# A change to a kernel

A Trainium2 kernel in raw Bass. Each change is traced through the code before it is run; then its result is given, and at the end why.

## The inputs

The reference program's inputs, by name, type and shape:

~~~text
L0_attn_a_x: float32 [4, 1024, 128]
L0_attn_a_W_kv_down: float32 [128, 128]
L0_attn_a_W_k_up: float32 [128, 128]
L0_attn_a_W_v_up: float32 [128, 128]
L0_attn_a_W_q: float32 [128, 128]
L0_attn_a_W_q_rope: float32 [128, 32]
L0_attn_a_W_k_rope: float32 [128, 32]
L0_attn_a_W_o: float32 [128, 128]
L0_attn_b_Wq: float32 [128, 128]
L0_attn_b_Wk: float32 [128, 128]
L0_attn_b_Wv: float32 [128, 128]
L0_ffn_router_w: float32 [8, 128]
L0_ffn_w1: float32 [8, 128, 512]
L0_ffn_b1: float32 [8, 512]
L0_ffn_w2: float32 [8, 512, 128]
L0_ffn_b2: float32 [8, 128]
~~~

## The kernel

This version passes the check below. Parts that the changes do not touch are left out, as marked.

~~~python
from contextlib import ExitStack
import concourse.bass as bass
from concourse import mybir
F32 = mybir.dt.float32
BF16 = mybir.dt.bfloat16
F32R = mybir.dt.float32r
I32, U32 = mybir.dt.int32, mybir.dt.uint32
ALU = mybir.AluOpType
ACT = mybir.ActivationFunctionType
AX = mybir.AxisListType
P = 128
B, T, D = 4, 1024, 128
NC = T // P
HALF = 512
NHALF = T // HALF
CPH = HALF // P
HD = 8
GH = 4
NG = D // HD // GH
STEPS = B * NG
DR = 32
NE, HID = 8, 512
# ... lines 23 to 27 left out
R = 2 * NE
# ... lines 29 to 31 left out
PRIME = 2
# ... lines 33 to 36 left out
def mk_program(nc, x_in, w_kv_down, w_k_up, w_v_up, w_q, w_q_rope, w_k_rope, w_o, wq_b, wk_b, wv_b,
               router_w, w1, b1, w2, b2, cos2, sin2, out):
    ctx = ExitStack()
    with ctx:
# ... lines 41 to 46 left out
        def sem(name, primed=True):
            names[0] += 1
            if primed and spare_sems:
                made = spare_sems.pop()
            else:
                made = ctx.enter_context(nc.semaphore(f"{name}_{names[0]}"))
            (fresh if primed else bare).append(made)
            return made
        def prime(e):
            for made in over:
                e.sem_clear(made)
            for made in fresh:
                e.sem_inc(made, PRIME)
            spare_sems.extend(ended)
            ended[:] = over
            over[:] = fresh
            fresh.clear()
        s_passed = sem("passed", False)
        s_primed = sem("primed", False)
        def passed(e):
            e.sem_inc(s_passed, 1)
        x_sb = sb("x_sb", [P, B * NC, D])
        ident = sb("ident", [P, P])
# ... lines 70 to 72 left out
        wa = sb("wa", [P, 5, D])
# ... lines 74 to 84 left out
        y_all = v_all
# ... lines 86 to 100 left out
        def of_phase():
            own = ExitStack()
            names[0] += 1
            tag = names[0]
            return (lambda name, shape, dt=F32: own.enter_context(nc.sbuf_tensor(f"{name}_{tag}", shape, dt))), own.close
        bank = [pb(f"bank{i}") for i in range(4)]
        wide = [pb(f"wide{i}_2") for i in range(2)]
        qk_dram = nc.dram_tensor("qk_parts", [2, 3, B, P, T], BF16, kind="Internal").ap()
        xn_dram = [nc.dram_tensor(f"xn_rows{h}", [2 * T, D], F32, kind="Internal").ap() for h in range(2)]
        acc_dram = [nc.dram_tensor(f"acc_rows{h}", [2 * T, D], F32, kind="Internal").ap() for h in range(2)]
        split_dram = nc.dram_tensor("qk_split", [2, 2, B, P, T], F32, kind="Internal").ap()
        rope_dram = nc.dram_tensor("rope_split", [2, B, 2 * DR, T], F32, kind="Internal").ap()
        def load():
            s_ld, s_b2, s_c, s_t = sem("loaded"), sem("b2_loaded"), sem("consts"), sem("turned")
            s_i = sem("ints")
            n_loads = 21
            with nc.Block() as block:
                @block.sync
                def _(e):
                    prime(e)
                    e.dma_start(x_sb[:, :, :], x_in.rearrange("b (c p) d -> p (b c) d", p=P)).then_inc(s_ld, 16)
                    for n, w in enumerate((w_q, w_kv_down, w_k_up, w_v_up, w_o)):
                        e.dma_start(wa[:, n, :], w).then_inc(s_ld, 16)
                    h = DR // 2
                    for n, w in ((0, w_q_rope), (2, w_k_rope)):
                        e.dma_start(wr[:, n, :], w).then_inc(s_ld, 16)
                        e.dma_start(wr[:, n + 1, 0:h], w[:, h:DR]).then_inc(s_ld, 16)
                        e.dma_start(wr[:, n + 1, h:DR], w[:, 0:h]).then_inc(s_ld, 16)
                    for n, w in enumerate((wq_b, wk_b, wv_b)):
                        e.dma_start(wbn[:, n, :], w).then_inc(s_ld, 16)
                    for n in range(2):
                        e.dma_start(cs[n * DR:(n + 1) * DR, :], cos2).then_inc(s_ld, 16)
                        e.dma_start(cs[(2 + n) * DR:(3 + n) * DR, :], sin2).then_inc(s_ld, 16)
                    e.dma_start(b1n[:, :], b1.rearrange("e (k p) -> (e k) p", p=P)).then_inc(s_ld, 16)
                    e.dma_start(rwn[:, :], router_w).then_inc(s_ld, 16)
                    e.wait_ge(s_c, PRIME + 5)
                    for n in range(2 * NC):
                        e.dma_start(b2blk[n * NE:(n + 1) * NE, n % 4, :], b2).then_inc(s_b2, 16)
                    e.wait_ge(s_ld, PRIME + 16 * n_loads)
                    e.wait_ge(s_b2, PRIME + 16 * 2 * NC)
                @block.gpsimd
                def _(e):
# ... lines 143 to 172 left out
                def _(e):
                    e.wait_ge(s_c, PRIME + 7)
                    e.wait_ge(s_ld, PRIME + 16 * n_loads)
                    for n in range(3):
                        e.transpose(bank[0][:, n * D:(n + 1) * D], wbn[:, n, :], ident[:, :])
                    e.transpose(bank[1][:, 0:NE * KH], b1n[:, :], ident[0:NE * KH, 0:NE * KH])
                    e.transpose(bank[1][:, 64:64 + NE], rwn[:, :], ident[0:NE, 0:NE]).then_inc(s_t, 1)
                @block.vector
                def _(e):
# ... lines 182 to 216 left out
        class Norm:
            def __init__(self, buf):
                self.xn_buf = [buf(f"xn{i}", [P, NC, D]) for i in range(2)]
                self.xnT_buf = [buf(f"xnT{i}", [P, T]) for i in range(2)]
                self.stats, self.lnv = buf("stats", [P, B * NC, 6]), buf("lnv", [P, 5, B * NC])
                self.var, self.std = sem("ln_var"), sem("ln_std")
                self.xn, self.tr, self.ev = sem("ln_xn"), sem("ln_tr"), sem("ln_ev")
                self.ch = sem("ln_chain")
# ... lines 225 to 247 left out
            def vector(self, e, b, par):
                e.wait_ge(self.tr, PRIME + (b - 1) * NHALF)
                for c in range(NC):
                    at = bass.ds(b * NC + c, 1)
                    ins = e.tensor_scalar(self.xn_buf[par][:, c, :], x_sb[:, at, :].rearrange("p o d -> p (o d)"),
                                          self.lnv[:, 2, at], self.lnv[:, 0, at], ALU.subtract, ALU.mult)
                    if c % CPH == CPH - 1:
                        ins.then_inc(self.xn, 1)
            def tensor(self, e, b, par):
                for h in range(NHALF):
                    e.wait_ge(self.ev, PRIME + (b - 1) * NHALF + h + 1)
                    e.wait_ge(self.xn, PRIME + b * NHALF + h + 1)
                    for c in range(CPH):
                        ins = e.transpose(bank[h][:, c * P:(c + 1) * P], self.xn_buf[par][:, h * CPH + c, :], ident[:, :])
                    ins.then_inc(self.tr, 1)
# ... lines 263 to 268 left out
        def project(latent, ahead_of):
            buf, give_back = of_phase()
            ln = Norm(buf)
            two = range(2)
# ... lines 273 to 277 left out
            s_mm, s_hi, s_r1, s_mid, s_lo = sem("proj"), sem("hi"), sem("resid"), sem("mid"), sem("lo")
# ... lines 279 to 286 left out
            with nc.Block() as block:
                @block.tensor
                def _(e):
                    ln.tensor(e, 0, 0)
                    def body(b, par, ahead):
# ... lines 292 to 309 left out
                        for h in range(NHALF):
                            if latent:
                                e.wait_ge(s_rt, PRIME + (b - 1) * NHALF + h + 1)
                                cols = slice(h * HALF, (h + 1) * HALF)
                                for sw in range(2):
                                    at = 2 * sw * DR
                                    e.matmul(wide[1][at:at + DR, cols], wr[:, sw, :], xnT[:, cols], start=True, stop=True,
                                             tile_position=(0, at), skip_group_check=True).then_inc(s_rp, 1)
                                    e.matmul(wide[1][at + DR:at + 2 * DR, cols], wr[:, 2 + sw, :], kin[:, cols], start=True, stop=True,
                                             tile_position=(0, at + DR), skip_group_check=True).then_inc(s_rp, 1)
# ... lines 320 to 328 left out
                def _(e):
# ... lines 330 to 366 left out
                def _(e):
# ... lines 368 to 397 left out
                def _(e):
                    ahead_of.ones(e)
                    def body(b, par, ahead):
                        for n in range(NQ if not latent else 0):
                            t, h = divmod(n, NHALF)
                            cols = slice(h * HALF, (h + 1) * HALF)
                            e.wait_ge(s_mid, PRIME + b * NQ + n + 1)
                            e.tensor_tensor(parts[par][:, t, 2, cols], resid[:, n, :], parts[par][:, t, 1, cols],
                                            ALU.subtract).then_inc(s_lo, 1)
                    batches(e, body)
                @block.sync
                def _(e):
# ... lines 410 to 433 left out
        class CausalStacks:
            NBUF = 3
            def __init__(self, buf):
                self.q, self.k = [], []
                self.s_one = sem("causal_ones", False)
                self.s_in = [[sem(f"causal_stack{i}{J}", False) for J in range(NHALF)] for i in range(self.NBUF)]
                self.grow(buf)
# ... lines 441 to 451 left out
            def load(self, e, s):
# ... lines 453 to 456 left out
                for J in range(NHALF):
                    cols = slice(J * HALF, (J + 1) * HALF)
                    for n, (of_q, of_k) in enumerate(RPAIRS):
                        for dst, t, part in ((self.q[at][:, J], 0, of_q), (self.k[at][:, :, cols], 1, of_k)):
                            rows = split_dram[t, part, b].rearrange("(g d j) t -> g d j t", g=NG, j=GH)
                            e.dma_start(dst[NROWR + n * HD:NROWR + (n + 1) * HD, :, :].bitcast(F32),
                                        rows[g, :, :, cols]).then_inc(self.s_in[at][J], 16)
                            if self.is_new(s):
                                src = rope_dram[part, b, t * DR:(t + 1) * DR, cols].rearrange("r (o x) -> r o x", o=1)
                                e.dma_start(dst[n * DR:(n + 1) * DR, :, :].bitcast(F32),
                                            src.broadcast_to([DR, GH, HALF])).then_inc(self.s_in[at][J], 16)
        def attend_causal(stacks, results):
            scale = float((HD + DR) ** -0.5)
            LEAD, NBUF = 27, stacks.NBUF
            FIRST, SECOND = 8, 16
            NP = FIRST + SECOND
            LAST = STEPS * NP
# ... lines 474 to 480 left out
            s_oev, s_ot, s_y, s_ych = sem("o_ev"), sem("o_turned"), sem("y"), sem("y_chain")
            s_vz, s_vs, s_cut = sem("v_init"), sem("v_stage"), sem("future_cut")
            buf, give_back = of_phase()
            of_stack, leave_stack = of_phase()
# ... lines 485 to 487 left out
            pT = buf("pT", [P, NPB, HALF])
            mx = [buf(f"mx{i}", [P, GH * CPH]) for i in range(2)]
            mx2 = [buf(f"mx2{i}", [P, 2, GH * CPH]) for i in range(2)]
            nmp = [buf(f"nmp{i}", [2 * GH * CPH, P], F32R) for i in range(2)]
            o_sb = buf("o_sb", [P, HALF])
# ... lines 493 to 499 stand in the diff
            def begins(H):
                return H // 2 * NP + H % 2 * FIRST
            def half_of(t):
                s, n = divmod(t, NP)
# ... lines 504 to 532 left out
            with nc.Block() as block:
                @block.tensor
                def _(e):
# ... lines 536 to 540 left out
                    def score(w, side):
# ... lines 542 to 547 left out
                        return e.matmul(wide[w % 2][:, col:col + width], q_st[at][0:KS, G % 2, j, c * P:(c + 1) * P],
                                        k_st[at][0:KS, j, kh * HALF:kh * HALF + width], start=not diag, stop=True,
                                        skip_group_check=True)
# ... lines 551 to 554 left out
                    def weigh(quad, half):
                        for i in range(GH):
# ... lines 557 to 560 left out
                            ins = e.matmul(bank[2 + J][32 * j:32 * (j + 1), qs], vst[s % 2][:, kc, j, :], pT[:, u % NPB, qs],
                                           start=(kc == 0 and half == 0), stop=(kc == (J + 1) * CPH - 1 and half == 1),
                                           tile_position=(0, 32 * j), skip_group_check=True)
# ... lines 564 to 566 left out
                    for t in range(-LEAD, LAST + 10):
# ... lines 568 to 594 left out
                        if w == LAST + 2:
                            e.wait_ge(s_m2, PRIME + 2 * STEPS)
                            e.wait_ge(s_sf, LAST - 1)
                            turn_max(LAST).then_inc(s_s, 1)
                        if 0 <= t - 3 < LAST and t % 2:
# ... lines 600 to 602 left out
                            if (t - 3) % NP == 0:
                                e.wait_ge(s_vs, PRIME + (t - 3) // NP + 1)
                            if t - 3 == begins(half_of(t - 3)) and half_of(t - 3) >= 2:
                                e.wait_ge(s_y, PRIME + half_of(t - 3) - 1)
# ... lines 607 to 610 left out
                        if t - 3 in ends:
                            H = ends[t - 3]
                            e.wait_ge(s_oev, PRIME + H + 1)
                            for c in range(CPH):
                                ins = e.transpose(bank[2 + H % 2][:, c * P:(c + 1) * P], o_sb[:, c * P:(c + 1) * P], ident[:, :])
                            ins.then_inc(s_ot, 1)
# ... lines 617 to 623 stand in the diff
                @block.vector
                def _(e):
                    def keep_max(w):
# ... lines 627 to 629 left out
                        e.tensor_copy(nmp[G % 2][:, :], wide[w % 2][0:2 * GH * CPH, col:col + P]).then_inc(s_m, 1)
                    steps = in_turn(join.vector(e), routed.vector(e))
                    for t in range(-LEAD, LAST + 10):
                        w = t + LEAD
                        if w < LAST:
# ... lines 635 to 647 left out
                        if w == LAST + 2:
                            e.wait_ge(s_s, LAST + 1)
                            keep_max(LAST)
                        if t - 4 in ends:
                            H = ends[t - 4]
                            e.wait_ge(s_ot, PRIME + H + 1)
                            if H >= 1:
                                e.wait_ge(s_y, PRIME + H)
# ... lines 656 to 667 left out
                def _(e):
                    steps = in_turn(join.scalar(e), routed.scalar(e))
                    for t in range(-LEAD, LAST + 10):
                        if 0 <= t < LAST:
                            for u in (2 * t, 2 * t + 1):
                                q0 = unit(u)[4]
                                e.wait_ge(s_st, PRIME + u + 1)
                                if u >= NPB:
                                    e.wait_ge(s_pv, PRIME + (u // GH - 1) * GH)
                                e.activation(pT[:, u % NPB, q0:HALF], bank[u % 2][:, q0:HALF], ACT.Exp, scale=scale).then_inc(s_p, 1)
                        if t - 1 in ends:
                            H = ends[t - 1]
                            e.wait_ge(s_pv, PRIME + 2 * begins(H + 1))
                            if H >= 1:
                                e.wait_ge(s_ot, PRIME + H)
                            e.activation(o_sb[:, :], bank[2 + H % 2][:, :], ACT.Copy).then_inc(s_oev, 1)
                        if t == BEGIN:
                            e.wait_ge(s_st, PRIME + 2 * NP * (STEPS - 1))
                        if t >= BEGIN:
                            next(steps, None)
                    drain(steps)
                @block.gpsimd
                def _(e):
# ... lines 691 to 696 left out
                    for n, v in enumerate(vst):
                        e.memset(v[:, :, :, HD:HD + 1], 1.0).then_inc(s_vz, 1)
                        e.wait_ge(s_vz, PRIME + n + 3)
# ... lines 700 to 706 stand in the diff
                            e.wait_ge(s_p, PRIME + (quad + 1) * GH)
                            tiles = pT[:, quad * GH % NPB:quad * GH % NPB + GH, q0:q0 + P]
                            e.affine_select(out=tiles, in_=tiles, compare_op=ALU.is_ge, fill=0.0, base=0,
# ... lines 710 to 723 left out
                        if t - 4 in ends:
                            H = ends[t - 4]
                            if H % 2 and H // 2 + 2 < STEPS:
                                s = H // 2 + 2
                                e.wait_ge(s_pv, PRIME + 2 * begins(H + 1))
                                e.tensor_copy(vst[s % 2][:, :, :, 0:HD],
                                              v_all[:, s // NG, s % NG, :, :].rearrange("p c (j d) -> p c j d", j=GH)).then_inc(s_vs, 1)
                @block.sync
                def _(e):
                    prime(e)
                    stacks.load(e, 1)
                    e.wait_ge(s_row[1], 16)
                    stacks.load(e, 2)
                    for s in range(STEPS - NBUF):
                        e.wait_ge(s_st, PRIME + 2 * NP * (s + 1))
                        stacks.load(e, s + NBUF)
                    for i in range(2):
                        e.wait_ge(s_row[i], STEPS * 16)
                    for b in range(2):
                        e.wait_ge(routed.xn, PRIME + 2 * (b + 1))
                        e.dma_start(xn_dram[0][b * T:(b + 1) * T, :].rearrange("(c p) d -> p c d", p=P), routed.xn_buf[b][:, :, :]
                                    ).then_inc(s_rows, 16)
                    e.wait_ge(s_rows, PRIME + 32)
            give_back()
            return routed
        class PlainStacks:
            NBUF = 3
            def __init__(self, buf):
                self.q = [buf(f"q_st{i}", [P, 2, T], BF16) for i in range(self.NBUF)]
                self.k = [buf(f"k_st{i}", [P, 2, T], BF16) for i in range(self.NBUF)]
                self.s_one = sem("plain_ones", False)
                self.s_in = [sem(f"plain_stack{i}", False) for i in range(self.NBUF)]
# ... lines 756 to 762 left out
            def head_rows(self, dst, t, s, r):
                rows = qk_dram[t].rearrange("n b (g d j) t -> n (b g) d j t", g=NG, j=GH)
# ... lines 765 to 779 left out
            def load(self, e, s):
                if s < self.NBUF:
                    e.wait_ge(self.s_one, 2 * s + 2)
                for t, stack in ((0, self.q), (1, self.k)):
                    for r in range(2):
                        for dst, src in self.head_rows(stack[s % self.NBUF], t, s, r):
                            e.dma_start(dst, src).then_inc(self.s_in[s % self.NBUF], 16)
        def attend_plain(stacks, results):
            scale = float(HD ** -0.5)
            LEAD, NP, NBUF = 26, 16, stacks.NBUF
            LAST = 2 * STEPS * NP
# ... lines 791 to 797 left out
            s_oev, s_ot, s_y, s_ych = sem("o_ev"), sem("o_turned"), sem("y"), sem("y_chain")
            s_vz, s_vs = sem("v_init"), sem("v_stage")
            buf, give_back = of_phase()
# ... lines 801 to 803 left out
            mx = [buf(f"mx{i}", [P, 2, GH, CPH]) for i in range(2)]
            mxw = [buf(f"mxw{i}", [P, GH, CPH]) for i in range(2)]
            mxr = buf("mxr", [P, GH, CPH])
# ... lines 807 to 813 stand in the diff
            rsum = buf("rsum", [P, CPH, GH, 1])
            def half_of(t):
                return t // NP
            def unit(u):
                s, within = divmod(u, 2 * NP * 2)
                J, within = divmod(within, NP * 2)
                kc, i = divmod(within, GH)
                return s, J, kc, HEADS[i]
            def score_at(w):
                G, n = divmod(w, NP)
# ... lines 824 to 834 left out
            with nc.Block() as block:
                @block.tensor
                def _(e):
                    def t_score(u):
                        s, J, kc, j = unit(u)
                        r, jj, at = j // 2, j % 2, s % NBUF
                        e.matmul(bank[u % 2][:, :], k_st[at][64 * r:64 * r + KROW, jj, kc * P:(kc + 1) * P],
                                 q_st[at][64 * r:64 * r + KROW, jj, J * HALF:(J + 1) * HALF],
                                 start=True, stop=True, tile_position=(64 * r, 0)).then_inc(s_st, 1)
# ... lines 844 to 849 left out
                    def weigh(quad, half):
                        for i in range(GH):
# ... lines 852 to 854 left out
                            ins = e.matmul(bank[2 + J][32 * j:32 * (j + 1), qs], vst[s % 2][:, kc, j, :], pT[:, u % NPB, qs],
                                           start=(kc == 0 and half == 0), stop=(kc == NC - 1 and half == 1),
                                           tile_position=(0, 32 * j), skip_group_check=True)
# ... lines 858 to 860 left out
                    for t in range(-LEAD, LAST + 8):
# ... lines 862 to 883 left out
                        if 0 <= t - 2 < LAST:
                            quad, half = divmod(t - 2, 2)
# ... lines 886 to 911 left out
                def _(e):
# ... lines 913 to 943 left out
                def _(e):
# ... lines 945 to 968 left out
                def _(e):
# ... lines 970 to 999 left out
                def _(e):
                    prime(e)
                    stacks.load(e, 1)
                    stacks.load(e, 2)
                    for t in range(-LEAD, LAST + 8):
                        G = turns_max(t)
                        if G is not None:
                            e.wait_ge(s_m, PRIME + G + 1)
                            s, J = divmod(G, 2)
                            for j in range(GH):
                                at = 64 * (j // 2) + MROW
                                e.dma_start(q_st[s % NBUF][at:at + 3, j % 2, J * HALF:(J + 1) * HALF],
                                            nmp[G % 2][3 * CPH * j:3 * CPH * (j + 1), :]).then_inc(s_row[G % 2], 16)
                        H = ends_half(t, 0)
                        if H is not None and H % 2 and H // 2 + NBUF < STEPS:
                            e.wait_ge(s_st, PRIME + (H + 1) * NP * 2)
                            stacks.load(e, H // 2 + NBUF)
                    for i in range(2):
                        e.wait_ge(s_row[i], PRIME + STEPS * 64)
                    for b in range(2):
                        e.wait_ge(routed.xn, PRIME + 2 * (b + 1))
                        e.dma_start(xn_dram[0][b * T:(b + 1) * T, :].rearrange("(c p) d -> p c d", p=P), routed.xn_buf[b][:, :, :]
                                    ).then_inc(s_rows, 16)
# ... lines 1023 to 1093 stand in the diff
                        e.wait_ge(self.ev, PRIME + q)
                        if q >= 2:
                            e.wait_ge(self.add, PRIME + q - 1)
                        for c in range(CPH):
                            ins = e.matmul(self.out[:, c * P:(c + 1) * P], self.stT[(q - 1) % 2][:, c * P:(c + 1) * P], wa[:, 4, :],
                                           start=True, stop=True)
# ... lines 1100 to 1109 stand in the diff
                for q in range(self.STEPS):
                    if q < 4:
                        e.wait_ge(self.t, PRIME + q + 1)
                        if q >= 2:
                            e.wait_ge(self.mm, PRIME + q - 1)
                        e.activation(self.stT[q % 2][:, :], self.turned[:, :], ACT.Copy).then_inc(self.ev, 1)
                    yield
            def vector(self, e):
# ... lines 1118 to 1146 stand in the diff
        def in_turn(*parts):
            for part in parts:
                yield from part
        class Router:
            STEPS = 29
            def __init__(self, buf, h, side, counts, kept):
                self.h, self.side = h, side
                self.stats, self.lnv = buf(f"stats{h}", [P, 2 * NC, 6]), buf(f"lnv{h}", [P, 5, 2 * NC])
                self.xn_buf = [buf(f"xn{h}{i}", [P, NC, D]) for i in range(2)]
# ... lines 1156 to 1179 left out
            def vector(self, e):
# ... lines 1181 to 1277 left out
                rows = slice(h * R, (h + 1) * R)
# ... lines 1279 to 1293 left out
            def scalar(self, e):
                yield
                e.wait_ge(self.var, PRIME + 1)
                e.activation(self.lnv[:, 4, :], self.lnv[:, 3, :], ACT.Sqrt).then_inc(self.std, 1)
                yield
                for q in range(4):
                    e.wait_ge(self.tr, PRIME + q + 1)
                    if q >= 2:
                        e.wait_ge(self.lg, PRIME + q - 1)
                    e.activation(self.xnT[q % 2][:, :], self.side[:, :], ACT.Copy).then_inc(self.ev, 1)
                    yield
                yield
                rows = self.prob.rearrange("p c b e -> p (c b e)")
                e.wait_ge(self.sub, PRIME + 1)
                e.activation(rows, rows, ACT.Exp).then_inc(self.exp, 1)
                for i in range(7, self.STEPS):
                    yield
            def tensor(self, e):
# ... lines 1312 to 1334 left out
                e.transpose(self.side[:, 0:P], self.prob.rearrange("p c b e -> p (c b e)"), ident[:, :]).then_inc(self.t, 1)
# ... lines 1336 to 1345 left out
                e.transpose(self.side[:, 0:P], self.slot[:, :], ident[:, :])
                e.transpose(self.side[:, P:2 * P], self.gate[:, :], ident[:, :]).then_inc(self.gt, 1)
                yield
                yield
                e.wait_ge(self.last_sum, PRIME + 1)
                e.matmul(self.totals[:, 8:9], same_rowf[:, :], self.tail[:, 5:6], start=True, stop=True).then_inc(self.tot, 1)
                yield
                yield
        def ffn(last, first_half):
            buf, give_back = of_phase()
# ... lines 1356 to 1361 stand in the diff
            gsl = [buf(f"gsl{i}", [P, NMH, 1]) for i in range(4)]
            xg = [buf(f"xg{i}", [P, NMH, D]) for i in two]
            yg = [buf(f"yg{i}", [P, NMH, D]) for i in two]
            xgT = [buf(f"xgT{i}", [P, HALF]) for i in two]
            hT = buf("hT", [P, KH, HALF])
# ... lines 1367 to 1373 stand in the diff
            s_sc = [sem(f"added{b}", False) for b in two]
            s_tr, s_xev, s_h, s_a = sem("turned"), sem("turned_ev"), sem("hidden"), sem("gelu")
            s_y, s_yev, s_yl = sem("expert_out"), sem("gated"), sem("last_out")
            s_lt, s_ltev, s_ylT, s_ylr, s_blk = (sem(n) for n in ("last_turned", "last_ev", "last_kept", "last_by_row", "last_blocks"))
            s_fin, s_add = sem("bias"), sem("bias_added")
            s_back, s_out = [sem(f"back{h}") for h in two], sem("out")
# ... lines 1380 to 1391 left out
            def advance(steps, n, slot):
                for _ in range(per_slot[n][slot] if n in per_slot else 0):
                    next(steps)
            with nc.Block() as block:
                @block.sync
                def _(e):
                    prime(e)
                    e.sem_inc(s_primed, 1)
                    def weights(ex):
                        e.dma_start(w1b[:, ex, :], w1[ex]).then_inc(s_w[ex], 16)
                        e.dma_start(w2b[:, ex, :, :], w2[ex].rearrange("(k p) d -> p k d", p=P)).then_inc(s_w[ex], 16)
# ... lines 1403 to 1412 stand in the diff
                    for h in two:
                        for b in two:
                            e.wait_ge(s_sc[b], 32 * NE * (h + 1))
                            e.dma_start(x_rows(2 * h + b), rows_of(acc_dram[h], b)).then_inc(s_back[h], 16)
                        if last:
                            for b in two:
                                e.wait_ge(s_add, PRIME + 4 * (h + 1))
                                e.dma_start(out[2 * h + b].rearrange("(c p) d -> p c d", p=P), x_rows(2 * h + b)).then_inc(s_out, 16)
                    if last:
                        e.wait_ge(s_out, PRIME + 16 * B)
                @block.gpsimd
                def _(e):
                    def gather(n):
                        h = n // NE
                        if n == NE:
                            e.wait_ge(s_rows, PRIME + 32)
                            e.wait_ge(half[h].last_at, PRIME + 1)
                        if n % NE == 0:
                            e.indirect_dma_start(xl[h][:, :], None, xn_dram[h],
                                                 bass.IndirectOffsetOnAxis(ap=half[h].last_tok[:, 0:1], axis=0)).then_inc(s_gl[h], 16)
                        e.wait_ge(s_ix, PRIME + n + 1)
                        if n >= 2:
                            e.wait_ge(s_tr, PRIME + n - 1)
                        for m in range(NMH):
                            e.indirect_dma_start(xg[n % 2][:, m, :], None, xn_dram[h],
# ... lines 1438 to 1445 stand in the diff
                                e.wait_ge(s_sc[b], 32 * n)
# ... lines 1447 to 1452 stand in the diff
                    for n in range(UNITS):
                        if n + 2 < UNITS and n + 2 != NE and n + 2 != NE + 1:
                            gather(n + 2)
# ... lines 1456 to 1458 left out
                @block.tensor
                def _(e):
                    def read_slots(n):
                        h, ex = divmod(n, NE)
                        e.wait_ge(s_pick, PRIME + n + 1)
                        if n == NE:
                            e.wait_ge(half[h].known, PRIME + 1)
# ... lines 1466 to 1472 left out
                    def turn_last(h):
                        e.wait_ge(s_gl[h], 16)
                        e.wait_ge(s_xev, PRIME + h * NE)
                        e.transpose(bank[0][:, 0:R], xl[h][:, :], ident[0:R, 0:R]).then_inc(s_lt, 1)
                        e.wait_ge(s_ltev, PRIME + h + 1)
                    def turn_out(h):
                        e.wait_ge(s_ylT, PRIME + h + 1)
                        e.transpose(yl_ps, ylT[h].rearrange("p c b e -> p (c b e)"), ident[:, :]).then_inc(s_ylr, 1)
# ... lines 1481 to 1483 left out
                    def finish(h, r):
                        to, rows = fin_bank[h][r], slice(2 * R * r, 2 * R * (r + 1))
                        if h == 0 and r:
                            e.wait_ge(s_add, PRIME + r)
                        for j in range(4):
                            e.matmul(to[:, j * P:(j + 1) * P], half[h].gate[rows, :], b2blk[rows, j, :],
                                     start=True, stop=False, tile_position=(2 * R * r, 0), skip_group_check=True)
                            ins = e.matmul(to[:, j * P:(j + 1) * P], half[h].last_one[rows, :], yl_blk[h][rows, j, :],
# ... lines 1492 to 1500 stand in the diff
                            turn_last(h)
                        e.wait_ge(s_g[n % 2], (n // 2 + 1) * NMH * 16)
                        e.wait_ge(s_xev, PRIME + n)
                        for m in range(NMH):
                            ins = e.transpose(bank[0][:, m * P:(m + 1) * P], xg[n % 2][:, m, :], ident[:, :])
# ... lines 1506 to 1508 left out
                        advance(other, n, 0)
                        if n < NE:
                            e.wait_ge(s_w[ex], PRIME + 32)
# ... lines 1512 to 1526 left out
                        for m in range(NMH):
                            for k in range(KH):
                                ins = e.matmul(y_ps[:, m * P:(m + 1) * P], hT[:, k, m * P:(m + 1) * P],
                                               w2b[:, ex, k, :], start=(k == 0), stop=(k == KH - 1))
                            if m == 1:
                                advance(other, n, 2)
                        ins.then_inc(s_y, 1)
# ... lines 1534 to 1539 stand in the diff
                        advance(other, n, 3)
                        if ex == NE - 1:
                            turn_out(h)
# ... lines 1543 to 1546 left out
                    for q in range(4):
                        finish(1, q)
                @block.scalar
# ... lines 1550 to 1555 stand in the diff
                            e.wait_ge(s_lt, PRIME + h + 1)
                            e.activation(xlT[h].rearrange("p b e -> p (b e)"), bank[0][:, 0:R], ACT.Copy).then_inc(s_ltev, 1)
                        e.wait_ge(s_tr, PRIME + n + 1)
                        if n >= 2:
                            e.wait_ge(s_h, PRIME + (n - 2) * TILES + KH)
                        e.activation(xgT[n % 2][:, :], bank[0][:, :], ACT.Copy).then_inc(s_xev, 1)
                        advance(other, n, 0)
                        for k in range(KH):
                            if k == 0:
                                e.wait_ge(s_y, PRIME + n)
                            e.wait_ge(s_h, PRIME + n * TILES + k + 1)
                            e.activation(hT[:, k, :], tile_bank[(n * TILES + k) % 2], ACT.Gelu,
                                         bias=b1t[:, ex * KH + k:ex * KH + k + 1]).then_inc(s_a, 1)
# ... lines 1569 to 1578 left out
                def _(e):
                    def pick(n):
                        h, ex = divmod(n, NE)
# ... lines 1582 to 1589 left out
                    def index(n):
# ... lines 1591 to 1594 left out
                        e.tensor_tensor(idxf[:, :], fsb[:, :, 0], fsb[:, :, 1], ALU.add).then_inc(s_fch, 1)
                        e.tensor_tensor(gpart[:, :], fsb[:, :, 2], fsb[:, :, 3], ALU.add).then_inc(s_fch, 1)
# ... lines 1597 to 1601 left out
                        e.tensor_tensor(gsl[n % 4][:, :, 0], gpart[:, :], fsb[:, :, 4], ALU.add).then_inc(s_gk, 1)
                    def blocks(h):
# ... lines 1604 to 1607 left out
                        for j in range(4):
                            ins = e.tensor_scalar(yl_blk[h][:, j, :], yl_ps, in_block[:, j:j + 1], half[h].found[:, 0:1].bitcast(F32),
                                                  ALU.mult, ALU.mult)
                        ins.then_inc(s_blk, 1)
                    def add_bias(h, q):
                        e.wait_ge(s_back[h], PRIME + 32)
# ... lines 1614 to 1623 stand in the diff
                        h, ex = divmod(n, NE)
                        advance(other, n, 0)
                        if n + 2 == NE:
# ... lines 1627 to 1629 left out
                        advance(other, n, 1)
# ... lines 1631 to 1636 left out
                        e.wait_ge(s_y, PRIME + n + 1)
# ... lines 1638 to 1641 left out
                        e.tensor_tensor(yg[n % 2][:, :, :], y_ps[:, :].rearrange("p (m d) -> p m d", m=NMH),
                                        gsl[n % 4][:, :, :].broadcast_to([P, NMH, D]), ALU.mult).then_inc(s_yev, 1)
# ... lines 1644 to 1649 left out
            give_back()
        misc, side = wide[1][:, 0:HALF], wide[1][:, HALF:2 * HALF]
        load()
        buf, give_back = of_phase()
        causal_stacks = CausalStacks(buf)
# ... lines 1655 to 1668 stand in the diff
        "L0_attn_b_Wv", "L0_ffn_router_w", "L0_ffn_w1", "L0_ffn_b1", "L0_ffn_w2", "L0_ffn_b2"]
def rope_tables():
    import numpy as np
    inv = (1.0 / 10000.0 ** (np.arange(0, DR, 2, dtype=np.float32) / np.float32(DR))).astype(np.float32)
    ang = np.outer(inv, np.arange(T, dtype=np.float32)).astype(np.float32)
# ... lines 1674 to 1690 left out
~~~

## The check

Each version is built for the chip and then run in the instruction-level simulator with its race detector on. The run must end, and the outputs must be finite and agree with the reference within bounds. A version can fail by a data race, a semaphore race, a deadlock, NaN or inf, wrong values, a read of memory that it has not written, or a refusal by the build. The simulator fills memory that was never written with NaN and refuses most reads of bytes that still belong to an earlier tile. The race detector takes semaphore waits and drains, with what follows from them, as order. Queue order serves between TensorE's matmuls and transposes, except in the row-tile case below; on another engine it does not order a compute instruction's write after an earlier compute instruction's read, whatever the distance. It also counts as data races, when nothing orders them, two engines on one PSUM bank and 32-partition quadrant, reads included; two matmuls from different row tiles of one tiling mode into one bank and quadrant; and two Pool instructions in which different Q7 cores both read or both write the same 16 partitions, the cores being counted from each operand's start partition. A wait on an engine's compute instruction covers its earlier compute instructions. Most reads of SBUF or PSUM bytes last written under another tensor's name are refused, padding included.

## Change 1, to the kernel above

~~~diff
--- before.py
+++ after.py
@@ -493,7 +493,7 @@
             rsum = buf("rsum", [P, CPH, GH, 1])
             stacks.grow(of_stack)
             leave_stack()
-            join = JoinProjected(buf, wide[0][:, 0:HALF], wide[1][:, 0:HALF])
+            join = JoinProjected(buf, 0, wide[0][:, 0:HALF], wide[1][:, 0:HALF])
             routed = Router(buf, 0, wide[1][:, HALF:2 * HALF], wide[0][:, HALF:2 * HALF], results)
             s_rows = sem("rows_out")
             BEGIN = LAST - LEAD + 4
@@ -617,7 +617,6 @@
                         if t == BEGIN:
                             e.wait_ge(s_sf, LAST)
                             e.wait_ge(s_m, PRIME + 2 * STEPS)
-                            e.wait_ge(s_y, PRIME + 4 * NG)
                         if t >= BEGIN:
                             next(steps, None)
                     drain(steps)
@@ -700,7 +699,12 @@
                     for s in range(2):
                         e.tensor_copy(vst[s][:, :, :, 0:HD], v_all[:, s // NG, s % NG, :, :].rearrange("p c (j d) -> p c j d", j=GH)
                                       ).then_inc(s_vs, 1)
+                    staging = join.gpsimd(e)
                     for t in range(-LEAD, LAST + 10):
+                        if t == LAST - 2 * NP:
+                            e.wait_ge(s_y, PRIME + 4 * NG)
+                        if t >= LAST - 2 * NP:
+                            next(staging, None)
                         if t % 2 == 0 and 2 <= t <= LAST and at_diagonal(t // 2 - 1):
                             quad = t // 2 - 1
                             q0 = unit(quad * GH)[4]
@@ -807,7 +811,7 @@
             mx3 = [buf(f"mx3{i}", [P, GH, 3, CPH], BF16) for i in range(2)]
             nmp = [buf(f"nmp{i}", [GH * 3 * CPH, P], BF16) for i in range(2)]
             o_sb = buf("o_sb", [P, HALF])
-            join = JoinPlain()
+            join = JoinPlain(0)
             routed = Router(buf, 0, wide[1][:, HALF:2 * HALF], wide[0][:, HALF:2 * HALF], results)
             s_rows = sem("rows_out")
             BEGIN = LAST - LEAD + 3
@@ -1023,71 +1027,19 @@
                     e.wait_ge(s_rows, PRIME + 32)
             give_back()
             return routed
-        def add_projected():
-            buf, give_back = of_phase()
-            stage = buf("stage", [P, NC, D])
-            stT = buf("stT", [P, T])
-            s_g, s_t, s_tev, s_mm, s_add = sem("gathered"), sem("turned"), sem("turned_ev"), sem("o_proj"), sem("added")
-            with nc.Block() as block:
-                @block.sync
-                def _(e):
-                    prime(e)
-                @block.gpsimd
-                def _(e):
-                    with e.Fori(0, B // 2) as b:
-                        e.wait_ge(s_t, PRIME + b * NHALF)
-                        passed(e)
-                        for g in range(NG):
-                            src = y_all[:, bass.ds(b + B // 2, 1), g, :, :].rearrange("p o c d -> p (o c) d")
-                            ins = e.tensor_copy(stage[:, :, g * 32:(g + 1) * 32], src)
-                        ins.then_inc(s_g, 1)
-                @block.tensor
-                def _(e):
-                    with e.Fori(0, B // 2) as b:
-                        e.wait_ge(s_g, PRIME + b + 1)
-                        for h in range(NHALF):
-                            for c in range(CPH):
-                                ins = e.transpose(bank[h][:, c * P:(c + 1) * P], stage[:, h * CPH + c, :], ident[:, :])
-                            ins.then_inc(s_t, 1)
-                        e.wait_ge(s_add, PRIME + b * NHALF)
-                        for h in range(NHALF):
-                            e.wait_ge(s_tev, PRIME + b * NHALF + h + 1)
-                            for c in range(CPH):
-                                at = h * CPH + c
-                                ins = e.matmul(bank[2 + h][:, c * P:(c + 1) * P], stT[:, at * P:(at + 1) * P],
-                                               wa[:, 4, :], start=True, stop=True)
-                            ins.then_inc(s_mm, 1)
-                @block.scalar
-                def _(e):
-                    with e.Fori(0, B // 2) as b:
-                        e.wait_ge(s_mm, PRIME + b * NHALF)
-                        for h in range(NHALF):
-                            e.wait_ge(s_t, PRIME + b * NHALF + h + 1)
-                            e.activation(stT[:, h * HALF:(h + 1) * HALF], bank[h][:, :], ACT.Copy).then_inc(s_tev, 1)
-                @block.vector
-                def _(e):
-                    with e.Fori(0, B // 2) as b:
-                        for h in range(NHALF):
-                            e.wait_ge(s_mm, PRIME + b * NHALF + h + 1)
-                            rows = x_sb[:, bass.ds(b * NC + B // 2 * NC + h * CPH, CPH), :]
-                            e.tensor_tensor(rows, bank[2 + h][:, :].rearrange("p (c d) -> p c d", c=CPH), rows,
-                                            ALU.add).then_inc(s_add, 1)
-            give_back()
-        def add_plain():
-            with nc.Block() as block:
-                @block.vector
-                def _(e):
-                    with e.Fori(0, B // 2) as b:
-                        for g in range(NG):
-                            rows = x_sb[:, bass.ds(b * NC + B // 2 * NC, NC), g * 32:(g + 1) * 32]
-                            y = y_all[:, bass.ds(b + B // 2, 1), g, :, :].rearrange("p o c d -> p (o c) d")
-                            e.tensor_tensor(rows, rows, y, ALU.add)
         class JoinProjected:
             STEPS = 5
-            def __init__(self, buf, turned, out):
-                self.turned, self.out = turned, out
-                self.stT = [buf(f"stT{i}", [P, HALF]) for i in range(2)]
+            def __init__(self, buf, h, turned, out):
+                self.h, self.turned, self.out = h, turned, out
+                self.stage = buf(f"stage{h}", [P, 2, NC, D])
+                self.stT = [buf(f"stT{h}{i}", [P, HALF]) for i in range(2)]
+                self.g = sem(f"staged{h}", False)
                 self.t, self.ev, self.mm, self.add = sem("turned"), sem("turned_ev"), sem("o_proj"), sem("added")
+            def gpsimd(self, e):
+                for b in range(2):
+                    for g in range(NG):
+                        e.tensor_copy(self.stage[:, b, :, g * 32:(g + 1) * 32], y_all[:, 2 * self.h + b, g, :, :]).then_inc(self.g, 1)
+                        yield
             def tensor(self, e):
                 for q in range(self.STEPS):
                     if q >= 1:
@@ -1100,10 +1052,9 @@
                         ins.then_inc(self.mm, 1)
                     if q < 4:
                         b, hh = divmod(q, 2)
+                        e.wait_ge(self.g, NG * (b + 1))
                         for c in range(CPH):
-                            for g in range(NG):
-                                ins = e.matmul(self.turned[g * 32:(g + 1) * 32, c * P:(c + 1) * P], y_all[:, b, g, hh * CPH + c, :],
-                                               ident[:, :], start=True, stop=True, tile_position=(0, g * 32), skip_group_check=True)
+                            ins = e.transpose(self.turned[:, c * P:(c + 1) * P], self.stage[:, b, hh * CPH + c, :], ident[:, :])
                         ins.then_inc(self.t, 1)
                     yield
             def scalar(self, e):
@@ -1118,29 +1069,36 @@
                 for q in range(self.STEPS):
                     if q >= 1:
                         e.wait_ge(self.mm, PRIME + q)
-                        rows = x_sb[:, (q - 1) * CPH:q * CPH, :]
+                        at = self.h * 2 * NC + (q - 1) * CPH
+                        rows = x_sb[:, at:at + CPH, :]
                         e.tensor_tensor(rows, self.out[:, :].rearrange("p (c d) -> p c d", c=CPH), rows, ALU.add).then_inc(self.add, 1)
                     if q == 4:
                         e.wait_ge(self.add, PRIME + 4)
                     yield
+            def added(self, e):
+                e.wait_ge(self.add, PRIME + 4)
         class JoinPlain:
-            STEPS = 2
-            def __init__(self):
-                self.add = sem("added")
+            def __init__(self, h):
+                self.h, self.add = h, sem("added")
+            def gpsimd(self, e):
+                return iter(())
             def tensor(self, e):
-                for b in range(self.STEPS):
+                for b in range(2):
                     yield
             def scalar(self, e):
-                for b in range(self.STEPS):
+                for b in range(2):
                     yield
             def vector(self, e):
-                for b in range(self.STEPS):
+                for b in range(2):
                     for g in range(NG):
-                        rows = x_sb[:, b * NC:(b + 1) * NC, g * 32:(g + 1) * 32]
-                        e.tensor_tensor(rows, rows, y_all[:, b, g, :, :], ALU.add).then_inc(self.add, 1)
+                        at = 2 * self.h + b
+                        rows = x_sb[:, at * NC:(at + 1) * NC, g * 32:(g + 1) * 32]
+                        e.tensor_tensor(rows, rows, y_all[:, at, g, :, :], ALU.add).then_inc(self.add, 1)
                     if b:
-                        e.wait_ge(self.add, PRIME + 2 * NG)
+                        self.added(e)
                     yield
+            def added(self, e):
+                e.wait_ge(self.add, PRIME + 2 * NG)
         def drain(steps):
             for _ in steps:
                 pass
@@ -1356,6 +1314,7 @@
             two = range(2)
             w1b, w2b = buf("w1b", [P, NE, HID]), buf("w2b", [P, NE, KH, D])
             half = [first_half, Router(buf, 1, side, bank[1], None)]
+            join = JoinPlain(1) if last else JoinProjected(buf, 1, bank[1], bank[3])
             picks = [[buf(f"picks{i}{b}", [P, NC, 2 * P], BF16) for b in two] for i in two]
             fsb, idxf, gpart = buf("fsb", [P, NMH, NFACT]), buf("idxf", [P, NMH]), buf("gpart", [P, NMH])
             idx = [buf(f"idx{i}", [P, NMH], U32) for i in range(4)]
@@ -1367,7 +1326,7 @@
             xl, xlT = [buf(f"xl{h}", [R, D]) for h in two], [buf(f"xlT{h}", [P, 2, NE]) for h in two]
             hl, ylT = buf("hl", [P, KH, 2]), [buf(f"ylT{h}", [P, NC, 2, NE]) for h in two]
             yl_blk = [buf(f"yl_blk{h}", [P, 4, D]) for h in two]
-            s_base, s_w, s_rows = sem("base_out"), [sem(f"weights{ex}") for ex in range(NE)], sem("rows_out")
+            s_base, s_w, s_rows = [sem(f"base_out{h}") for h in two], [sem(f"weights{ex}") for ex in range(NE)], sem("rows_out")
             s_pick, s_pk, s_f, s_fch, s_ix, s_gk = (sem(n) for n in ("picks", "picks_read", "slot_facts", "facts_chain", "indices", "gates"))
             s_g = [sem(f"gathered{i}", False) for i in two]
             s_gl = [sem(f"last_gathered{h}", False) for h in two]
@@ -1403,10 +1362,12 @@
                     weights(0)
                     weights(1)
                     for h in two:
+                        if h:
+                            join.added(e)
                         e.dma_start(acc_dram[h].rearrange("(n p) d -> p n d", p=P), x_sb[:, h * 2 * NC:(h + 1) * 2 * NC, :]
-                                    ).then_inc(s_base, 16)
-                    for ex in range(2, NE):
-                        weights(ex)
+                                    ).then_inc(s_base[h], 16)
+                        for ex in range(2 + 3 * h, 5 + 3 * h):
+                            weights(ex)
                     for b in two:
                         e.wait_ge(half[1].xn, PRIME + 2 * (b + 1))
                         e.dma_start(rows_of(xn_dram[1], b), half[1].xn_buf[b][:, :, :]).then_inc(s_rows, 16)
@@ -1438,8 +1399,8 @@
                                                  bass.IndirectOffsetOnAxis(ap=idx[n % 4][:, m:m + 1], axis=0)
                                                  ).then_inc(s_g[n % 2], 16)
                     def scatter(n):
-                        if n == 0:
-                            e.wait_ge(s_base, PRIME + 32)
+                        if n % NE == 0:
+                            e.wait_ge(s_base[n // NE], PRIME + 16)
                         e.wait_ge(s_yev, PRIME + n + 1)
                         for b in two:
                             if n >= 1:
@@ -1447,6 +1408,7 @@
                             for m in (2 * b, 2 * b + 1):
                                 e.indirect_dma_start(acc_dram[n // NE], bass.IndirectOffsetOnAxis(ap=idx[n % 4][:, m:m + 1], axis=0),
                                                      yg[n % 2][:, m, :], None, compute_op=ALU.add).then_inc(s_sc[b], 16)
+                    drain(join.gpsimd(e))
                     e.wait_ge(s_primed, 1 + last)
                     gather(0)
                     gather(1)
@@ -1492,9 +1454,13 @@
                                            start=False, stop=True, tile_position=(2 * R * r, 0), skip_group_check=True)
                         ins.then_inc(s_fin, 1)
                     e.wait_ge(s_primed, 1 + last)
-                    other = half[1].tensor(e)
+                    other, added = half[1].tensor(e), join.tensor(e)
+                    next(added)
                     read_slots(0)
+                    for _ in range(2):
+                        next(added, None)
                     read_slots(1)
+                    drain(added)
                     for n in range(UNITS):
                         h, ex = divmod(n, NE)
                         if ex == 0:
@@ -1534,6 +1500,8 @@
                         e.wait_ge(s_a, PRIME + n * TILES + KH + 1)
                         if n == NE:
                             e.wait_ge(s_blk, PRIME + 1)
+                        if n == 0:
+                            join.added(e)
                         for k in range(KH):
                             ins = e.matmul(ylT_ps[:, ex, :], w2b[:, ex, k, :], hl[:, k, :], start=(k == 0), stop=(k == KH - 1))
                         ins.then_inc(s_yl, 1)
@@ -1550,6 +1518,7 @@
                 def _(e):
                     e.wait_ge(s_primed, 1 + last)
                     other = half[1].scalar(e)
+                    drain(join.scalar(e))
                     for n in range(UNITS):
                         h, ex = divmod(n, NE)
                         if ex == 0:
@@ -1614,10 +1583,14 @@
                         e.wait_ge(s_fin, PRIME + 4 * h + q + 1)
                         rows = x_sb[:, h * 2 * NC:(h + 1) * 2 * NC, :].rearrange("p (b r c) d -> p r c b d", b=2, c=2)[:, q]
                         e.tensor_tensor(rows, fin_bank[h][q].rearrange("p (c b d) -> p c b d", c=2, b=2), rows, ALU.add).then_inc(s_add, 1)
-                    other = half[1].vector(e)
+                    other, added = half[1].vector(e), join.vector(e)
                     pick(0)
+                    next(added)
                     index(0)
+                    for _ in range(2):
+                        next(added, None)
                     pick(1)
+                    drain(added)
                     index(1)
                     pick(2)
                     for n in range(UNITS):
@@ -1655,14 +1628,12 @@
         project(True, causal_stacks)
         routed = attend_causal(causal_stacks, kept)
         give_back()
-        add_projected()
         ffn(False, routed)
         buf, give_back = of_phase()
         plain_stacks = PlainStacks(buf)
         project(False, plain_stacks)
         routed = attend_plain(plain_stacks, kept)
         give_back()
-        add_plain()
         ffn(True, routed)
 _INS = ["L0_attn_a_x", "L0_attn_a_W_kv_down", "L0_attn_a_W_k_up", "L0_attn_a_W_v_up", "L0_attn_a_W_q",
         "L0_attn_a_W_q_rope", "L0_attn_a_W_k_rope", "L0_attn_a_W_o", "L0_attn_b_Wq", "L0_attn_b_Wk",
~~~

### Trace

1. Hunks in order.
- attend_causal constructs `JoinProjected(buf, 0, wide[0][:, 0:HALF], wide[1][:, 0:HALF])`.
- Tensor drops `e.wait_ge(s_y, PRIME + 4 * NG)` at BEGIN.
- Pool in attend_causal gains `staging`, which reads y_all and writes `stage0`.
- attend_plain uses `JoinPlain(0)`.
- add_projected and add_plain go, with their blocks, one `prime(e)` and the `passed(e)` call.
- JoinProjected gains `stage` [P,2,8,128], bare semaphore `g`, `gpsimd` and `added`; its tensor part transposes `stage`.
- JoinPlain takes h and loses STEPS.
- ffn builds a join for h=1 on bank[1] and bank[3]; `s_base` becomes two semaphores; weights are loaded in two groups; scatter's base wait is per half; Pool, PE, ACT and DVE run the join before the unit loop; PE waits `join.added(e)` before ylT_ps at n == 0.
- The two add calls at the bottom go.

2. Staging in attend_causal. NG = 128/8/4 = 4, STEPS = 16, NP = 24, LAST = 384. Batches 0 and 1 are steps 0..7, halves 0..15, so `PRIME + 4 * NG` means sixteen y increments, all from Vector in half order. Pool waits at t = 336. Half 15 ends at work index 192, so no later Pool work is needed for it: no cycle. The generator yields eight times, t = 336..343, within a loop that runs to 393. First trip: `stage[:, 0, :, 0:32]` from `y_all[:, 0, 0, :, :]`, both [P,8,32]. Last: b=1, g=3, columns 96..127. Every column of `stage` is written.

3. Does PE read `stage` early? PE has `e.wait_ge(self.g, NG * (b + 1))`: 4 for q = 0,1 and 8 for q = 2,3. `g` is bare, starts at 0 and has one increment per copy from one engine. At BEGIN = 384-27+4 = 361 PE begins, and the staging depends only on s_y. The removed s_y wait protected PE's own read of y_all, and PE no longer reads it. The wide[0]/wide[1] reuse is still held by the remaining `s_sf` and `s_m` waits.

4. Pool neighbours. The staging copies sit between `affine_select` on pT and the vst copies. All operands start at partition 0, so each Q7 core keeps its own 16 partitions. `stage` is written once per region, with no write after read. Vector's y writes at that time are for later batches, hence other bytes than batches 0 and 1.

5. New transpose: `self.turned[:, c*P:(c+1)*P]` from `stage[:, b, hh*CPH+c, :]` is 128x128 fp32 into fp32 PSUM with the fp32 identity. Four give 512 columns, one bank. The old matmuls placed y column g*32+d on output partition g*32+d, and the transpose of the staged row gives the same. Values agree.

6. ffn join, PE and ACT and DVE by hand (layer one). PE q0: wait g 4, four transposes into bank[1], t+1. ACT: wait t PRIME+1, copy to stT0, ev+1. PE then read_slots(0), which waits for pick(0), and DVE issues pick(0) first. DVE `next(added)` at q0 does nothing, then index(0) needs read_slots(0): available. PE q1: wait ev PRIME+1, matmul to bank[3], mm+1, transposes. PE q2: ev+2, add PRIME+1. DVE q1 after index(0): wait mm PRIME+1, add+1; q2: mm PRIME+2, add+1. Then DVE pick(1), PE read_slots(1). PE q3 waits add PRIME+2, already given; q4 waits add PRIME+3, given by DVE q3 within the drain. DVE q4 waits mm PRIME+4. Nothing waits backwards. index(1) comes after the drain on DVE and needs read_slots(1), which PE issues before its drain.

7. Is bank[1] or bank[3] reused too early? Before bank[1] is rewritten, PE holds `ev` PRIME+q, and q4 holds ev PRIME+4, so ACT's reads are over before the router's counts go into bank[1]. bank[3] is last read by DVE at add 4. PE's next guarded use is ylT_ps, behind `if n == 0: join.added(e)`. The placements of y_ps, tile_bank, the slot facts and ylT_ps are in lines left out. `misc` and `side` are the halves of wide[1], and the single new guard suits ylT_ps being the bank[3] user. That cannot be proved from the print.

8. Join in layer two. `JoinPlain(1)`: DVE `next(added)` does b=0, i.e. four adds on x_sb rows 16..23 with y_all[:, 2]; the next call does b=1, batch 3, then waits `PRIME + 2 * NG` = PRIME+8. The second `next(added, None)` exhausts it. Could DVE increment `add` before sync's prime? No s_primed wait is printed for DVE here. Every waiter wants PRIME+8, the full total of prime plus eight increments, so no other set of increments can meet it. In layer one DVE increments add only after mm, whose producer PE waited on s_primed.

9. x_sb consumers for half 1. Sync: `if h: join.added(e)` precedes the DMA of x_sb into acc_dram[1]. The half-1 router's vector part runs in the unit loop after `drain(added)`, and the join's vector part ends with a wait on add. The copy back to x_sb waits `s_sc` 32*NE*2, and scatter(8) waited `s_base[1]` PRIME+16, so the base read is over. scatter(0) waits s_base[0] PRIME+16: one DMA, one semaphore, full count.

10. Weights: h=0 gives range(2,5), h=1 gives range(5,8): experts 2..7 once each. Sync blocked in join.added has already queued experts 0..4 and the join needs none. No deadlock. Pool runs `drain(join.gpsimd(e))` first with no wait; its y_all data come from an earlier block.

11. Rotation of semaphores without add_projected's prime. Prime k clears phase k-1's set and hands out the set cleared at prime k-1. ffn now clears attend_causal's set itself. Does ffn wait on any of those? `half[h].last_at` and `half[h].known` are waited only at n == NE, so h=1, the new router. `half[1].xn` likewise. The cleared set has no user. `s_primed` is raised only by ffn. Only load's set (plus any leftover) is spare for ffn now, so more new semaphores are made. A rough count stays under the 256 on the core, of which some are reserved, though it cannot be totalled.

12. Did anything depend on `passed`? Its printed definition only increments s_passed, and no printed line waits on it. JoinPlain.STEPS has no printed reader besides the replaced loops.

13. Space. attend_causal grows by 2*8*128*4 = 8 KiB, ffn by 8+4 = 12 KiB. ffn's visible buffers leave much room. attend_causal holds three large stacks and pT of unseen depth NPB, so its total cannot be formed. This is the main unknown.

14. Weighing. No ordering gap or wrong index turned up. The riskiest new access is PE's write of bank[3] for ylT_ps after DVE's join read, closed by `if n == 0: join.added(e)`. Next is Pool's read of y_all, closed by `e.wait_ge(s_y, PRIME + 4 * NG)`. The residual risks are SBUF space in attend_causal and unseen bank placement. The forecast is a pass.

Verdict before the run: it passes the check (chance of passing: 77 in 100).

### Result

The version failed with a data race.

~~~text
RaceCondition: Single-core race (core 0)
WRITE(stage0_56) without proper synchronization with prior op WRITE(q_st2_57) that updates max_rows0_39 to 240, but this WRITE only waited on max_rows0_39 >= 224. The prior op is SDMA packets on SWDGE queue 0 (qPoolDynamic) engines 8,9 (#28 on engine 0).
Prior Instruction I-10755 :  PL DMACopy wait:S[max_kept_45]>=31 out=[dt.float32@q_st2_57_set+491520:[[4096, 2], [128, 16], [1, 128]]] in=[dt.float32@nmp0_56_set:[[128, 32], [1, 1], [1, 128]]] queue=qPoolDynamic mode=Copy oob_is_err=True cce_op=AluOpType.bypass single_packet=False ant_dge_precooked=False  update:S[max_rows0_39]+=16
Current Instruction I-10768 :  PL TensorCopy wait:S[y_51]>=18 out=[dt.float32@stage0_56_set:[[2048, 128], [128, 8], [1, 32]]] in=[dt.float32@v_all_set:[[4096, 128], [1, 256]]]  update:S[staged0_58]++1
~~~

## Trying a fix

Pool's first staging copy, waiting `y_51` >= 18, overwrites bytes used by `q_st2_57`. `stacks.grow(of_stack)` likely allocates that stack, and `leave_stack()` frees its space just before `JoinProjected` allocates `stage0_56`. The prior DMA waits for 31 = PRIME + 29, so it carries maximum row 28, the first of step 14; 14 % 3 is 2. It raises `max_rows0_39` to 15 * 16 = 240, while the copy is ordered only after 224. The change's `t == LAST - 2 * NP` is 336, where step 14 starts. A repair can hold staging until PE has finished with step 14, as ACT's s_st wait does for `stT`. Waiting for that DMA alone would leave PE's reads open; separate storage needs unproved space. All eight copies must be issued together: spread over later trips, they would deadlock with PE's g wait.

~~~diff
--- before.py
+++ after.py
@@ -700,10 +700,9 @@
                         e.tensor_copy(vst[s][:, :, :, 0:HD], v_all[:, s // NG, s % NG, :, :].rearrange("p c (j d) -> p c j d", j=GH)
                                       ).then_inc(s_vs, 1)
-                    staging = join.gpsimd(e)
                     for t in range(-LEAD, LAST + 10):
-                        if t == LAST - 2 * NP:
+                        if t == BEGIN:
+                            e.wait_ge(s_st, PRIME + 2 * NP * (STEPS - 1))
                             e.wait_ge(s_y, PRIME + 4 * NG)
-                        if t >= LAST - 2 * NP:
-                            next(staging, None)
+                            drain(join.gpsimd(e))
                         if t % 2 == 0 and 2 <= t <= LAST and at_diagonal(t // 2 - 1):
                             quad = t // 2 - 1
~~~

The wait asks for 2 + 720 score increments, so PE has read stack 2 for the last time, after the DMAs that filled it. PE may block for `g` at 361, but Pool then needs only PE's scores through 359 and old y results, and issues all eight copies before its next mask. No cycle appears. No space or semaphore is added, and the build already succeeded. The left-out Pool lines and the untested ffn join remain the risks. Chance of passing: 77 in 100.

The patched version passed the check.

The pass confirms that starting all staging after `s_st` reaches 722 removes the race; no chip ran it. The patch cures the fault and gives up the early start at 336 and staging spread over trips. "All eight copies must be issued together" is too strong: two per trip from 361 would finish at 364, before that trip's mask. The deadlock argument also rests on left-out PE lines. Storage made for `stage0` before `stacks.grow(of_stack)` would be another place to mend, if the space is there.

## Why change 1 failed

The rule that decides comes from the message and the check: an access to shared bytes needs an order after the earlier tensor's last use. The tags bear out the allocation that the try called likely: `stage0_56` and `nmp0_56` come from `buf`, and `q_st2_57` from the next `of_phase()` call, `of_stack`. Before the change, the join began at BEGIN, and ACT's `s_st` wait put its first write to SBUF after step 14's scores. A chip would be harmed too: staging can overwrite query rows that TensorE has yet to read, and the Trainium skill's DMA page says that only the full semaphore count shows that data has landed.

The trace in hindsight. No step visited the allocation order `stacks.grow(of_stack)`, `leave_stack()`, `join = JoinProjected(...)`, though it stands in the first hunk. Step 4 is false in "with no write after read": it treated `stage` as private memory and compared it only with `y_all`, `pT` and `vst`. Step 2 computed t = 336 but asked only whether y was ready, not whose bytes the destination had been. Step 3 read off that the staging waits only for `s_y` and did not ask what else it must wait for. Step 13 added 8 KiB to the attend_causal total without noticing that the join can reuse the freed stack space, so that growth need not raise the peak. Step 14 is false in "No ordering gap": it ranked the `y_all` read as a leading risk and left out the write that failed. The deciding counts of step 2, the sixteen y increments and t = 336, hold; the patched version keeps the first and moves the second to BEGIN.

To carry over. When a change adds a buffer after another allocation scope is closed, or moves such a buffer's first write earlier, find which tensors' bytes it may inherit and look for the order that puts its first write after their last uses, DMA writes included.
